# A change to a kernel

A Trainium2 kernel in Tile for eight cores. Each change is traced through the code before it is run; then its result is given, and at the end why.

## The inputs

From the reference program:

~~~python
kernel_name = 'mk_adj_preln_d1_adj_r2_481446'
_drawn_inputs = setup_float32
def setup_float32(seed: int=0):
    np.random.seed(seed)
    _w = jnp.asarray
    def _rec_inputs():
        import jax
        import jax.numpy as jnp
        _gk = jax.random.key(0)
        x = 7.22e-05 + 1 * jax.random.normal(jax.random.fold_in(_gk, 1), (64, 128, 1024), jnp.float32)
        _a = jax.random.bernoulli(jax.random.fold_in(_gk, 2), 0.125, (128, 128))
        _a = jnp.logical_or(_a, jnp.swapaxes(_a, -1, -2))
        _a = jnp.logical_or(_a, jnp.eye(128, dtype=bool))
        _af = _a.astype(jnp.float32)
        _af = _af * jax.random.uniform(jax.random.fold_in(_gk, 3), (128, 128), jnp.float32, 0.05, 0.27663)
        adj = _af
        return (x, adj)
    x, adj = _rec_inputs()
    def _L0_gnn_setup():
        import jax, jax.numpy as jnp
        import numpy as np
        N, B, T = (1024, 16, 128)
        key = jax.random.key(0)
        k1, k2, k3, k4 = jax.random.split(key, 4)
        x = jax.random.normal(k1, (B, T, N), dtype=jnp.float32)
        weight = jax.random.normal(k2, (T, T), dtype=jnp.float32) * (1.0 / np.sqrt(T))
        bias = jax.random.normal(k3, (T,), dtype=jnp.float32) * 0.01
        u = jax.random.uniform(k4, (N * N, 2), dtype=jnp.float32, minval=1e-06, maxval=1.0 - 1e-06)
        gumbel = -jnp.log(-jnp.log(u))
        return {'x': x, 'weight': weight, 'bias': bias, 'gumbel': gumbel}
    _L0_gnn_all = _L0_gnn_setup()
    _L0_gnn_in = {k: v for k, v in _L0_gnn_all.items() if k in ('bias', 'gumbel')}
    del _L0_gnn_all
    return {'x': x, 'adj': adj, 'L0_gnn_bias': _L0_gnn_in['bias'], 'L0_gnn_gumbel': _L0_gnn_in['gumbel']}
def setup_float32(seed=0):
    import zlib
    import numpy as np
    out = dict(_drawn_inputs(seed))
    spreads = {}
    factors = {'L0_gnn_bias': 8.0, 'L0_gnn_gumbel': 3.781}
    for name, (base, spread) in spreads.items():
        noise = np.random.default_rng([zlib.crc32(name.encode()), seed]).standard_normal(out[name].shape)
        drawn = base * np.exp(spread * noise) if base else spread * noise
        out[name] = jnp.asarray(drawn.astype(out[name].dtype))
    for name, factor in factors.items():
        out[name] = (out[name] * factor).astype(out[name].dtype)
    return out
def setup_inputs():
    return {k: jnp.asarray(v).astype(jnp.bfloat16) for k, v in setup_float32(0).items()}
~~~

## The kernel

This version passes the check below.

~~~python
from concourse import mybir
import concourse.bass as bass
from concourse.libnrt import ArmIdentity, get_dma_mask_from_physical
BF = mybir.dt.bfloat16
F32 = mybir.dt.float32
F16 = mybir.dt.float16
OP = mybir.AluOpType
ACT = mybir.ActivationFunctionType
ET = mybir.EngineType
GROUPS = [list(range(8))]
B, T, N, NB, NA = 8, 128, 1024, 8, 4
PACK = 2048.0
ROUND = 1.5 * 2.0 ** 34
def input_shard_spec():
    return {"x": (("core_a", "core_b", "hbm"), None, None)}
def _rank_map():
    table = {}
    for k in range(128):
        arm = ArmIdentity(k, n=128)
        table[arm.logical] = arm.pa
    return table
def kernel(tc, ins, outs):
    nc = tc.nc
    out = outs[0]
    x, wt, bias, gum = ins["x"], ins["adj"], ins["L0_gnn_bias"], ins["L0_gnn_gumbel"]
    phys = _rank_map()
    def pieces(b):
        n = (4, 4, 2, 2, 2, 1, 1, 1)[b]
        return [(i * N // n, (i + 1) * N // n) for i in range(n)]
    def n_sem(bs):
        return sum(len(pieces(b)) for b in bs)
    def links(rs):
        return sum(
            bin(get_dma_mask_from_physical(phys[r].phys, phys[0].phys)).count("1") for r in rs
        )
    ov = out[:, :, :].rearrange("(r b) t n -> b t r n", b=B)
    near_r, far_r, all_r = (1, 4), (4, 8), (1, 8)
    def own(b, lo, hi):
        nc.sync.dma_start(out=out[b][:, lo:hi], in_=xt[b][:, lo:hi])
    def others(oc, sem, slot, b, lo, hi, rr):
        src = slot[:, rr[0] - 1:rr[1] - 1, lo:hi]
        oc.wait_inc(sem, links(range(*rr)), acquire=[src])
        nc.sync.dma_start(out=ov[b][:, rr[0]:rr[1], lo:hi], in_=src)
    def ship(oc, bs, slot, sems, entry):
        for arm in tc.SwitchCoreId([ET.Pool], n=128):
            me = arm.logical % 8
            if me == 0:
                oc.wait_entry_barrier(synchronizes=entry)
                continue
            to = phys[arm.logical - me]
            mask = get_dma_mask_from_physical(arm.pa.phys, to.phys)
            for b in bs:
                for lo, hi in pieces(b):
                    oc.remote_dma(
                        slot(b)[:, me - 1, lo:hi], xt[b][:, lo:hi],
                        remote_sem=sems[b, lo][0 if me < 4 else 1],
                        pid=to.pnc, routing_id=to.rid, dma_engine_mask=mask,
                    )
    keep = tc.sbuf_pool(name="keep", bufs=1)
    keep_p = keep.__enter__()
    psum = tc.psum_pool(name="psum", bufs=4)
    psum_p = psum.__enter__()
    def bank(shape=(128, 512), dt=F32):
        return psum_p.tile(list(shape), dt, name="ps", tag="ps")
    def xbank():
        return psum_p.tile([128, 512], F32, name="px", tag="px")
    xt = [keep_p.tile([128, N], BF, name=f"x{b}") for b in range(B)]
    xw = keep_p.tile([128, NB, B, 128], BF, name="xw")
    wg = [keep_p.tile([128, 8, 256], BF, name=f"wg{q}") for q in range(4)]
    dvg = keep_p.tile([128, 8], F32, name="dvg")
    dbg = keep_p.tile([128, 8, 128], BF, name="dbg")
    bias_s = keep_p.tile([128, 1], BF, name="bias_s")
    bias_f = keep_p.tile([128, 1], F32, name="bias_f")
    wk = [keep_p.tile([128, 256], BF, name=f"wk{q}") for q in range(4)]
    ident = keep_p.tile([128, 128], BF, name="ident")
    ones_b = keep_p.tile([128, 128], BF, name="ones_b")
    recv_a = keep_p.tile([128, NA, 7, N], BF, name="recv_a")
    fin_pool = tc.sbuf_pool(name="fin", bufs=2)
    fin = fin_pool.__enter__()
    pro = tc.sbuf_pool(name="pro", bufs=1)
    pro_p = pro.__enter__()
    def sb(name, shape, dt=BF):
        return pro_p.tile(list(shape), dt, name=name)
    part = sb("part", [128, 8, 128])
    e1 = sb("e1", [128, 8, 128])
    xn_own = sb("xn_own", [128, 128])
    xn = sb("xn", [128, 8, 128])
    dp = sb("dp", [128, 8], F32)
    dvb = sb("dvb", [128, 8])
    dpg = sb("dpg", [128, 8, 8], F32)
    g_own = [sb(f"g_own{q}", [128, 128], F16) for q in range(4)]
    g = [sb(f"g{q}", [128, 8, 128], F16) for q in range(4)]
    w_s = sb("w_s", [128, 128])
    for b in range(B):
        nc.sync.dma_start(out=xt[b][:], in_=x[b])
    nc.sync.dma_start(out=w_s[:], in_=wt[:, :])
    eps_t = sb("eps_t", [128, 1], F32)
    tiny_t = sb("tiny_t", [128, 1], F32)
    warm = sb("warm", [128, 1], F32)
    nc.vector.memset(eps_t[:], 1e-5)
    nc.vector.memset(tiny_t[:], 1e-30)
    nc.scalar.activation(warm[:], eps_t[:], ACT.Abs_reciprocal_sqrt)
    nident = sb("nident", [128, 128])
    big = sb("big", [128, 128])
    unround_t = sb("unround_t", [128, 1], F32)
    nc.vector.memset(unround_t[:], -ROUND / PACK)
    nc.vector.memset(ones_b[:], 1.0)
    def eye(t, v):
        nc.gpsimd.memset(t, 0.0)
        nc.gpsimd.affine_select(
            out=t, in_=t, pattern=[[-1, 128]], compare_op=OP.not_equal,
            fill=v, base=0, channel_multiplier=1,
        )
    with tc.collective(
        replica_groups=GROUPS,
        shared_outs=[e1[:], xn[:], *[t[:] for t in g], *[w[:] for w in wg], dpg[:], recv_a[:]],
        sems=12 + 4 + n_sem(range(NA)),
    ) as cc:
      with tc.manual_schedule(engines={ET.PE, ET.Activation, ET.DVE, ET.Pool}):
        s = cc.sems
        pid = nc.partition_id()
        grow = sb("grow", [128, N, 2])
        gcol = sb("gcol", [128, NB, 128, 2])
        gv = gum[:, :].rearrange("(i j) c -> i (j c)", j=N)
        nc.sync.dma_start(
            out=grow[:].rearrange("p j c -> p (j c)"), in_=gv[bass.ds(pid * 128, 128), :]
        )
        nc.sync.dma_start(
            out=gcol[:].rearrange("p m j c -> p m (j c)"),
            in_=gv.rearrange("(m p) f -> p m f", p=128)[:, :, bass.ds(pid * 256, 256)],
        )
        nc.sync.dma_start(out=bias_s[:], in_=bias[:].rearrange("(p f) -> p f", f=1))
        eye(ident[:], 1.0)
        eye(nident[:], -1.0)
        eye(big[:], PACK)
        h = [sb(f"h{b}", [128, N]) for b in range(B)]
        wb = [sb(f"wb{b}", [128, 128]) for b in range(B)]
        diag = [sb(f"diag{b}", [128, 128]) for b in range(B)]
        spans = ((0, 224), (224, 512), (512, 736), (736, 1024))
        pavg = [bank((128, hi - lo)) for lo, hi in spans]
        negm = sb("negm", [128, B], F32)
        ssq = sb("ssq", [128, B], F32)
        rstd = sb("rstd", [128, B], F32)
        piv = sb("piv", [128, 2, 2], F32)
        stats = sb("stats", [128, 2, 6], F32)
        mv = sb("mv", [128, 2], F32)
        junk_v = sb("junk_v", [128, N])
        junk_a = sb("junk_a", [128, N])
        pend = []
        def xw_mm(b):
            for c in range(2):
                pxw = xbank()
                for mm in range(4):
                    m = c * 4 + mm
                    nc.tensor.matmul(
                        pxw[:, mm * 128:(mm + 1) * 128], h[b][:, m * 128:(m + 1) * 128], wb[b][:],
                        start=True, stop=True,
                    )
                pend.append((b, c, pxw))
        def xw_evac(n, eng=None):
            for _ in range(n):
                b, c, pxw = pend.pop(0)
                o, i = xw[:, c * 4:c * 4 + 4, b, :], pxw[:].rearrange("p (m o) -> p m o", m=4)
                if eng is nc.vector:
                    nc.vector.tensor_copy(o, i)
                else:
                    nc.scalar.copy(o, i)
        def col(t, b):
            return t[:, b:b + 1]
        def scaled(dst, src, b):
            nc.gpsimd.tensor_tensor(dst, src, col(rstd, b).to_broadcast([128, 128]), OP.mult)
        def total(b):
            nc.vector.tensor_scalar(
                junk_v[:], xt[b][:], -1.0 / N, 0.0, OP.mult, OP.add, accum_out=col(negm, b)
            )
        def square(b, shift):
            nc.scalar.activation(
                junk_a[:], xt[b][:], ACT.Square, bias=shift, accum_out=col(ssq, b)
            )
        def relu(b):
            nc.vector.tensor_scalar(h[b][:], xt[b][:], col(negm, b), 0.0, OP.add, OP.max)
        def root(s0, s1):
            nc.scalar.activation(
                rstd[:, s0:s1], ssq[:, s0:s1], ACT.Abs_reciprocal_sqrt, bias=eps_t[:], scale=1.0 / N
            )
        def avg_mm(b):
            for ps, (lo, hi) in zip(pavg, spans):
                nc.tensor.matmul(
                    ps[:], diag[b][:], h[b][:, lo:hi], start=(b == 1), stop=(b == 7)
                )
        d_row = sb("d_row", [128, N], F32)
        def keep_warm(n, src, ps):
            for _ in range(n):
                nc.tensor.matmul(ps[:], ident[:], src, start=True, stop=True)
        keep_warm(12, xt[0][:, 0:512], xbank())
        for b in range(2):
            nc.vector.tensor_scalar(piv[:, 0, b:b + 1], xt[b][:, 0:1], -1.0, None, OP.mult)
            square(b, piv[:, 0, b:b + 1])
            total(b)
            if b == 0:
                nc.gpsimd.tensor_scalar(h[0][:], xt[0][:], negm[:, 0:1], 0.0, OP.add, OP.max)
        nc.vector.tensor_tensor(piv[:, 1, :], piv[:, 0, :], negm[:, 0:2], OP.subtract)
        total(2)
        nc.vector.tensor_tensor(piv[:, 0, :], piv[:, 1, :], piv[:, 1, :], OP.mult)
        relu(1)
        nc.vector.scalar_tensor_tensor(
            ssq[:, 0:2], piv[:, 0, :], -float(N), ssq[:, 0:2], OP.mult, OP.add
        )
        nc.vector.tensor_scalar(ssq[:, 0:2], ssq[:, 0:2], 0.0, None, OP.max)
        total(3)
        square(2, col(negm, 2))
        root(0, 2)
        square(3, col(negm, 3))
        nc.vector.bn_stats(stats[:, 0, :], xt[4][:, 0:512])
        total(5)
        square(5, col(negm, 5))
        nc.vector.bn_stats(stats[:, 1, :], xt[4][:, 512:1024])
        total(6)
        root(2, 4)
        square(6, col(negm, 6))
        nc.vector.bn_aggr(mv[:], stats[:].rearrange("p k f -> p (k f)"))
        relu(2)
        nc.vector.tensor_scalar(col(ssq, 4), mv[:, 1:2], float(N), None, OP.mult)
        nc.vector.tensor_scalar(col(negm, 4), mv[:, 0:1], -1.0, None, OP.mult)
        total(7)
        root(4, 7)
        square(7, col(negm, 7))
        root(7, 8)
        relu(3)
        relu(4)
        relu(5)
        relu(6)
        relu(7)
        nc.vector.tensor_scalar(diag[7][:], ident[:], col(rstd, 7), None, OP.mult)
        for b in range(2):
            scaled(diag[b][:], ident[:], b)
        for b in range(2):
            scaled(wb[b][:], w_s[:], b)
        for b in range(2, 7):
            scaled(diag[b][:], ident[:], b)
        for b in range(2, 5):
            scaled(wb[b][:], w_s[:], b)
        for b in (1, 0):
            avg_mm(b)
        for b in range(2):
            xw_mm(b)
        for b in range(2, 8):
            avg_mm(b)
        pf = part[:].rearrange("p s f -> p (s f)")
        for i, (lo, hi) in enumerate(spans):
            (nc.scalar.copy if i % 2 else nc.vector.tensor_copy)(pf[:, lo:hi], pavg[i][:])
        inc = cc.remote_dma_broadcast_einops(
            e1[:], part[:], remote_sem=s[0], rearrange="R p S f -> S p R f"
        )
        cc.wait_inc(s[0], inc, acquire=[e1[:]])
        nc.gpsimd.tensor_tensor(d_row[:], grow[:, :, 1], grow[:, :, 0], OP.subtract)
        thr_row = sb("thr_row", [128, N], F32)
        pts = []
        for c in range(2):
            pt = bank()
            for mm in range(4):
                m = c * 4 + mm
                o = pt[:, mm * 128:(mm + 1) * 128]
                nc.tensor.matmul(o, gcol[:, m, :, 1], ident[:], start=True, stop=False)
                nc.tensor.matmul(o, gcol[:, m, :, 0], nident[:], start=False, stop=True)
            pts.append(pt)
        xw_evac(4)
        xw_mm(2)
        pa = bank([128, 128])
        for r in range(8):
            nc.tensor.matmul(pa[:], ident[:], e1[:, r, :], start=(r == 0), stop=(r == 7))
        sq = sb("sq", [128, 128])
        nrm = sb("nrm", [128, 128], F32)
        nc.scalar.activation(sq[:], pa[:], ACT.Square)
        pss = bank([128, 128])
        nc.tensor.matmul(pss[:], ones_b[:], sq[:], start=True, stop=True)
        nc.scalar.activation(nrm[:], pss[:], ACT.Abs_reciprocal_sqrt, bias=tiny_t[:])
        nc.vector.scalar_tensor_tensor(xn_own[:], nrm[:], 1.0 / 64e-12, pa[:], OP.min, OP.mult)
        inc = cc.remote_dma_broadcast_einops(
            xn[:], xn_own[:], remote_sem=s[1], repeat="R p f -> S p R f"
        )
        cc.wait_inc(s[1], inc, acquire=[xn[:]])
        nc.gpsimd.tensor_copy(bias_f[:], bias_s[:])
        for b in range(5, 8):
            scaled(wb[b][:], w_s[:], b)
        for c in range(2):
            nc.vector.tensor_tensor(
                thr_row[:, c * 512:(c + 1) * 512], d_row[:, c * 512:(c + 1) * 512], pts[c][:], OP.min
            )
        sl = thr_row[:, bass.ds(pid * 128, 128)]
        nc.vector.scalar_tensor_tensor(sl, ident[:], -1e30, sl, OP.mult, OP.add)
        xw_mm(3)
        xw_evac(2)
        xw_mm(4)
        xw_evac(4)
        nm_row = sb("nm_row", [128, N])
        adj = sb("adj", [128, N])
        nm_col = sb("nm_col", [128, NB, 128], F16)
        cnt = sb("cnt", [128, 6], F32)
        pcs = [bank() for _ in range(2)]
        pks = [bank() for _ in range(2)]
        pns = [xbank() for _ in range(2)]
        for c in range(2):
            nc.tensor.matmul(
                pcs[c][:], xn_own[:],
                xn[:, c * 4:c * 4 + 4, :].rearrange("p r f -> p (r f)"), start=True, stop=True,
            )
        keep_warm(1, h[2][:, 0:512], pks[0])
        for q in range(4):
            o = q % 2 * 256
            sl = slice(q * 256, q * 256 + 256)
            nc.vector.scalar_tensor_tensor(
                nm_row[:, sl], pcs[q // 2][:, o:o + 256], 1.0, thr_row[:, sl],
                OP.mult, OP.is_gt, accum_out=cnt[:, q:q + 1],
            )
        for q in range(4):
            pq = pks[q % 2][:, q // 2 * 128:q // 2 * 128 + 128]
            for c, w in enumerate((nident, big)):
                lo = (q * 2 + c) * 128
                nc.tensor.matmul(pq, w[:], nm_row[:, lo:lo + 128], start=(c == 0), stop=(c == 1))
            nc.scalar.copy(g_own[q][:], pq)
            inc = cc.remote_dma_broadcast_einops(
                g[q][:], g_own[q][:], remote_sem=s[2 + q], repeat="R p f -> S p R f"
            )
            cc.wait_inc(s[2 + q], inc, acquire=[g[q][:]])
            for m in (q * 2, q * 2 + 1):
                nc.tensor.matmul(
                    pns[q // 2][:, m % 4 * 128:m % 4 * 128 + 128],
                    nm_row[:, m * 128:m * 128 + 128], ident[:], start=True, stop=True,
                )
            if q == 2:
                nc.scalar.copy(
                    nm_col[:, 0:4, :], pns[0][:].rearrange("p (m f) -> p m f", m=4)
                )
        nc.scalar.copy(nm_col[:, 4:8, :], pns[1][:].rearrange("p (m f) -> p m f", m=4))
        xw_mm(5)
        xw_evac(2)
        nc.vector.tensor_reduce(cnt[:, 4:5], cnt[:, 0:4], mybir.AxisListType.X, OP.add)
        nc.vector.tensor_scalar(cnt[:, 5:6], cnt[:, 4:5], 1.0, -1e30, OP.is_le, OP.mult)
        for c in range(2):
            sl = slice(c * 512, c * 512 + 512)
            nc.vector.scalar_tensor_tensor(
                adj[:, sl], pcs[c][:], cnt[:, 5:6], d_row[:, sl], OP.add, OP.is_gt
            )
        sent = iter(s[7:12])
        def send_w(q, lo=0, hi=256):
            sem = next(sent)
            inc = cc.remote_dma_broadcast_einops(
                wg[q][:, :, lo:hi], wk[q][:, lo:hi], remote_sem=sem, repeat="R p f -> S p R f"
            )
            cc.wait_inc(sem, inc, acquire=[wg[q][:, :, lo:hi]])
        second = [sb(f"second{q}", [128, 128], F32) for q in range(4)]
        csq = [sb(f"csq{q}", [128, 256]) for q in range(4)]
        def weigh(q, lo, hi):
            nc.vector.tensor_tensor(
                wk[q][:, lo:hi], csq[q][:, lo:hi], adj[:, q * 256 + lo:q * 256 + hi], OP.mult
            )
        for q in range(4):
            pc = bank((128, 128))
            for r in range(8):
                nc.tensor.matmul(
                    pc[:], nm_col[:, r, :], g[q][:, r, :], start=(r == 0), stop=(r == 7)
                )
            first_m = sb(f"first{q}", [128, 128], F32)
            nc.vector.tensor_scalar(second[q][:], pc[:], PACK / 4, ROUND, OP.add, OP.add)
            if q in (1, 3):
                weigh(q - 1, 128, 256)
            nc.vector.scalar_tensor_tensor(
                first_m[:], second[q][:], ROUND, pc[:], OP.subtract, OP.subtract
            )
            if q in (1, 3):
                weigh(q - 1, 0, 128)
            if q == 1:
                send_w(0)
            if q == 2:
                weigh(1, 0, 256)
                send_w(1, 0, 128)
            nc.scalar.activation(
                csq[q][:, 128:256], second[q][:], ACT.Square, bias=unround_t[:], scale=1.0 / PACK
            )
            nc.scalar.activation(csq[q][:, 0:128], first_m[:], ACT.Square)
        weigh(3, 128, 256)
        weigh(3, 0, 128)
        xw_mm(6)
        xw_mm(7)
        pd = bank([128, 8])
        for k in range(NB):
            nc.tensor.matmul(
                pd[:, k:k + 1], wk[k // 2][:, (k % 2) * 128:(k % 2) * 128 + 128], ones_b[:, 0:1],
                start=True, stop=True,
            )
        nc.vector.tensor_copy(dp[:], pd[:])
        inc = cc.remote_dma_broadcast_einops(dpg[:], dp[:], remote_sem=s[6], repeat="R p f -> S p R f")
        cc.wait_inc(s[6], inc, acquire=[dpg[:]])
        send_w(1, 128, 256)
        for q in range(2, 4):
            send_w(q)
        keep_warm(4, nm_row[:, 0:512], bank())
        xw_evac(3)
        dd = sb("dd", [128, 4, 8], F32)
        nc.vector.tensor_reduce(
            dd[:, 0, :], dpg[:].rearrange("p r k -> p k r"), mybir.AxisListType.X, OP.add
        )
        nc.vector.tensor_scalar(dd[:, 1, :], dd[:, 0, :], 1.0, None, OP.max)
        nc.scalar.activation(dd[:, 2, :], dd[:, 1, :], ACT.Abs_reciprocal_sqrt)
        nc.vector.tensor_scalar(dd[:, 3, :], dd[:, 0, :], 1.0, None, OP.min)
        nc.vector.tensor_tensor(dvg[:], dd[:, 2, :], dd[:, 3, :], OP.mult)
        nc.vector.tensor_tensor(dvb[:], dd[:, 2, :], dd[:, 3, :], OP.mult)
        nc.gpsimd.tensor_tensor(
            xw[:, 7, 0], xw[:, 7, 0], dvg[:, 7:8].to_broadcast([128, 128]), OP.mult
        )
        for m in range(5):
            nc.vector.tensor_scalar(xw[:, m, 0], xw[:, m, 0], dvg[:, m:m + 1], None, OP.mult)
        for m in range(5, NB - 1):
            nc.scalar.activation(xw[:, m, 0], xw[:, m, 0], ACT.Copy, scale=dvg[:, m:m + 1])
        def part_mm(po, b, lo, hi, ms=range(8)):
            for q in range(lo // 256, hi // 256):
                for m in ms:
                    nc.tensor.matmul(
                        po[:, q * 256 - lo:q * 256 - lo + 256],
                        xw[:, m, b, :], wg[q][:, m, :],
                        start=(m == ms[0]), stop=(m == ms[-1]),
                    )
        def finish(po, b, lo, hi):
            tmp = fin.tile([128, 512], F32, name="tmp")
            nc.vector.tensor_tensor(
                tmp[:, 0:hi - lo], po[:, 0:hi - lo],
                dbg[:, lo // 128:hi // 128, :].rearrange("p r f -> p (r f)"), OP.mult,
            )
            xs = xt[b][:, lo:hi]
            nc.vector.scalar_tensor_tensor(xs, tmp[:, 0:hi - lo], bias_f[:], xs, OP.add, OP.add)
        def cuts(b):
            n = 256 if b < 2 else 512
            return [(lo, lo + n) for lo in range(0, N, n)]
        first = [(0, q * 256, q * 256 + 256) for q in range(4)]
        banks = {}
        dbb = [bank() for _ in range(2)]
        def spread(r0, r1):
            c = r0 // 4
            for r in range(r0, r1):
                nc.tensor.matmul(
                    dbb[c][:, (r - c * 4) * 128:(r - c * 4 + 1) * 128],
                    dvb[:, r:r + 1].to_broadcast([128, 128]), ident[:], start=True, stop=True,
                )
            o = (r0 - c * 4) * 128
            nc.scalar.copy(
                dbg[:, r0:r1, :].rearrange("p r f -> p (r f)"), dbb[c][:, o:o + (r1 - r0) * 128]
            )
        spread(0, 2)
        for i, p in enumerate(first):
            banks[p] = bank() if i < 2 else xbank()
            part_mm(banks[p], *p, ms=(0, 5, 1, 7, 2, 6, 3, 4) if i == 0 else range(8))
            finish(banks[p], *p)
            if i == 0:
                spread(2, 4)
                spread(4, 8)
                xw_evac(1)
        for b0, b1 in ((1, 2), (2, 4), (4, 8)):
            for m in range(NB):
                v = xw[:, m, b0:b1].rearrange("p b o -> p (b o)")
                nc.scalar.activation(v, v, ACT.Copy, scale=dvg[:, m:m + 1])
        for b in range(1, B):
            for i, (lo, hi) in enumerate(cuts(b)):
                po = bank() if i % 2 else xbank()
                part_mm(po, b, lo, hi)
                finish(po, b, lo, hi)
      it = iter(cc.sems[12:])
      sems = {
          (b, lo): [next(it), next(it)] if b == 0 else [next(it)] * 2
          for b in range(NA) for lo, _ in pieces(b)
      }
      ship(cc, range(NA), lambda b: recv_a[:, b], sems, [recv_a[:]])
      with tc.If(pid == 0):
          ps = pieces(0)
          own(0, *ps[0])
          for i, p in enumerate(ps):
              others(cc, sems[0, p[0]][0], recv_a[:, 0], 0, *p, near_r)
              if i < 3:
                  own(0, *ps[i + 1])
              others(cc, sems[0, p[0]][1], recv_a[:, 0], 0, *p, far_r)
          for b in range(1, NA):
              for lo, hi in pieces(b):
                  own(b, lo, hi)
                  others(cc, sems[b, lo][0], recv_a[:, b], b, lo, hi, all_r)
    pro.__exit__(None, None, None)
    rpool = tc.sbuf_pool(name="rpool", bufs=1)
    rp = rpool.__enter__()
    recv_b = rp.tile([128, B - NA, 7, N], BF, name="recv_b")
    rest = range(NA, B)
    with tc.collective(replica_groups=GROUPS, shared_outs=[recv_b[:]], sems=n_sem(rest), stream="out") as oc:
        it = iter(oc.sems)
        sems = {(b, lo): [next(it)] * 2 for b in rest for lo, _ in pieces(b)}
        ship(oc, rest, lambda b: recv_b[:, b - NA], sems, [recv_b[:]])
        with tc.If(pid == 0):
            for b in rest:
                for lo, hi in pieces(b):
                    own(b, lo, hi)
                    others(oc, sems[b, lo][0], recv_b[:, b - NA], b, lo, hi, all_r)
    rpool.__exit__(None, None, None)
    fin_pool.__exit__(None, None, None)
    psum.__exit__(None, None, None)
    keep.__exit__(None, None, None)
~~~

## The check

Each version is built for the chip and then run in the instruction-level simulator with its race detector on. The run must end, and the outputs must be finite and agree with the reference within bounds. A version can fail by a data race, a semaphore race, a deadlock, NaN or inf, wrong values, a read of memory that it has not written, or a refusal by the build. The simulator fills memory that was never written with NaN and refuses most reads of bytes that still belong to an earlier tile. Tile gives a tile its slot at its first write; tiles of one tag take their slots in the order in which the code first writes them, while other ready work may be reordered; a deadlock over slots is found when the kernel is built.

## Change 1, to the kernel above

~~~diff
--- before.py
+++ after.py
@@ -68,10 +68,10 @@
     xw = keep_p.tile([128, NB, B, 128], BF, name="xw")
     wg = [keep_p.tile([128, 8, 256], BF, name=f"wg{q}") for q in range(4)]
     dvg = keep_p.tile([128, 8], F32, name="dvg")
-    dbg = keep_p.tile([128, 8, 128], BF, name="dbg")
+    dbg = keep_p.tile([128, N], BF, name="dbg")
     bias_s = keep_p.tile([128, 1], BF, name="bias_s")
     bias_f = keep_p.tile([128, 1], F32, name="bias_f")
-    wk = [keep_p.tile([128, 256], BF, name=f"wk{q}") for q in range(4)]
+    wk = keep_p.tile([128, N], BF, name="wk")
     ident = keep_p.tile([128, 128], BF, name="ident")
     ones_b = keep_p.tile([128, 128], BF, name="ones_b")
     recv_a = keep_p.tile([128, NA, 7, N], BF, name="recv_a")
@@ -81,15 +81,16 @@
     pro_p = pro.__enter__()
     def sb(name, shape, dt=BF):
         return pro_p.tile(list(shape), dt, name=name)
-    part = sb("part", [128, 8, 128])
-    e1 = sb("e1", [128, 8, 128])
+    part = sb("part", [128, 2, 8, 64])
+    e1 = sb("e1", [128, 2, 8, 64])
     xn_own = sb("xn_own", [128, 128])
-    xn = sb("xn", [128, 8, 128])
+    xn = sb("xn", [128, 2, 8, 64])
     dp = sb("dp", [128, 8], F32)
     dvb = sb("dvb", [128, 8])
     dpg = sb("dpg", [128, 8, 8], F32)
-    g_own = [sb(f"g_own{q}", [128, 128], F16) for q in range(4)]
-    g = [sb(f"g{q}", [128, 8, 128], F16) for q in range(4)]
+    pack = ((0, 128), (256, 128), (512, 128), (768, 64), (896, 64))
+    g_own = [sb(f"g_own{lo}", [128, n], F16) for lo, n in pack]
+    g = [sb(f"g{lo}", [128, 8, n], F16) for lo, n in pack]
     w_s = sb("w_s", [128, 128])
     for b in range(B):
         nc.sync.dma_start(out=xt[b][:], in_=x[b])
@@ -114,7 +115,7 @@
     with tc.collective(
         replica_groups=GROUPS,
         shared_outs=[e1[:], xn[:], *[t[:] for t in g], *[w[:] for w in wg], dpg[:], recv_a[:]],
-        sems=12 + 4 + n_sem(range(NA)),
+        sems=15 + 4 + n_sem(range(NA)),
     ) as cc:
       with tc.manual_schedule(engines={ET.PE, ET.Activation, ET.DVE, ET.Pool}):
         s = cc.sems
@@ -122,13 +123,17 @@
         grow = sb("grow", [128, N, 2])
         gcol = sb("gcol", [128, NB, 128, 2])
         gv = gum[:, :].rearrange("(i j) c -> i (j c)", j=N)
-        nc.sync.dma_start(
-            out=grow[:].rearrange("p j c -> p (j c)"), in_=gv[bass.ds(pid * 128, 128), :]
-        )
-        nc.sync.dma_start(
-            out=gcol[:].rearrange("p m j c -> p m (j c)"),
-            in_=gv.rearrange("(m p) f -> p m f", p=128)[:, :, bass.ds(pid * 256, 256)],
-        )
+        gt = gv.rearrange("(m p) f -> p m f", p=128)
+        for i in range(2):
+            nc.sync.dma_start(
+                out=grow[i * 64:i * 64 + 64].rearrange("p j c -> p (j c)"),
+                in_=gv[i * 512:i * 512 + 512][bass.ds(pid * 64, 64), :],
+            )
+        for i in range(2):
+            nc.sync.dma_start(
+                out=gcol[:, :, i * 64:i * 64 + 64, :].rearrange("p m j c -> p m (j c)"),
+                in_=gt[:, :, i * 1024:i * 1024 + 1024][:, :, bass.ds(pid * 128, 128)],
+            )
         nc.sync.dma_start(out=bias_s[:], in_=bias[:].rearrange("(p f) -> p f", f=1))
         eye(ident[:], 1.0)
         eye(nident[:], -1.0)
@@ -136,7 +141,7 @@
         h = [sb(f"h{b}", [128, N]) for b in range(B)]
         wb = [sb(f"wb{b}", [128, 128]) for b in range(B)]
         diag = [sb(f"diag{b}", [128, 128]) for b in range(B)]
-        spans = ((0, 224), (224, 512), (512, 736), (736, 1024))
+        spans = ((0, 192), (192, 512), (512, 704), (704, 1024))
         pavg = [bank((128, hi - lo)) for lo, hi in spans]
         negm = sb("negm", [128, B], F32)
         ssq = sb("ssq", [128, B], F32)
@@ -147,13 +152,22 @@
         junk_v = sb("junk_v", [128, N])
         junk_a = sb("junk_a", [128, N])
         pend = []
+        def owned(t, r):
+            return t[:, r * 128:r * 128 + 128]
+        def natural(t, lo, hi):
+            v = t[:].rearrange("p (r h i) -> p h r i", r=8, h=2)
+            return v if hi - lo == N else v[:, lo // 512, lo % 512 // 64:(hi - 1) % 512 // 64 + 1, :]
+        def split(ap, n):
+            if n == N:
+                return ap.rearrange("p (h r i) -> p h r i", h=2, r=8)
+            return ap.rearrange("p (r i) -> p r i", i=64)
         def xw_mm(b):
             for c in range(2):
                 pxw = xbank()
                 for mm in range(4):
                     m = c * 4 + mm
                     nc.tensor.matmul(
-                        pxw[:, mm * 128:(mm + 1) * 128], h[b][:, m * 128:(m + 1) * 128], wb[b][:],
+                        pxw[:, mm * 128:(mm + 1) * 128], owned(h[b], m), wb[b][:],
                         start=True, stop=True,
                     )
                 pend.append((b, c, pxw))
@@ -178,7 +192,9 @@
                 junk_a[:], xt[b][:], ACT.Square, bias=shift, accum_out=col(ssq, b)
             )
         def relu(b):
-            nc.vector.tensor_scalar(h[b][:], xt[b][:], col(negm, b), 0.0, OP.add, OP.max)
+            nc.vector.tensor_scalar(
+                natural(h[b], 0, N), split(xt[b][:], N), col(negm, b), 0.0, OP.add, OP.max
+            )
         def root(s0, s1):
             nc.scalar.activation(
                 rstd[:, s0:s1], ssq[:, s0:s1], ACT.Abs_reciprocal_sqrt, bias=eps_t[:], scale=1.0 / N
@@ -186,7 +202,7 @@
         def avg_mm(b):
             for ps, (lo, hi) in zip(pavg, spans):
                 nc.tensor.matmul(
-                    ps[:], diag[b][:], h[b][:, lo:hi], start=(b == 1), stop=(b == 7)
+                    ps[:], diag[b][:], natural(h[b], lo, hi), start=(b == 1), stop=(b == 7)
                 )
         d_row = sb("d_row", [128, N], F32)
         def keep_warm(n, src, ps):
@@ -198,7 +214,9 @@
             square(b, piv[:, 0, b:b + 1])
             total(b)
             if b == 0:
-                nc.gpsimd.tensor_scalar(h[0][:], xt[0][:], negm[:, 0:1], 0.0, OP.add, OP.max)
+                nc.gpsimd.tensor_scalar(
+                    natural(h[0], 0, N), split(xt[0][:], N), negm[:, 0:1], 0.0, OP.add, OP.max
+                )
         nc.vector.tensor_tensor(piv[:, 1, :], piv[:, 0, :], negm[:, 0:2], OP.subtract)
         total(2)
         nc.vector.tensor_tensor(piv[:, 0, :], piv[:, 1, :], piv[:, 1, :], OP.mult)
@@ -246,14 +264,16 @@
             xw_mm(b)
         for b in range(2, 8):
             avg_mm(b)
-        pf = part[:].rearrange("p s f -> p (s f)")
+        pf = part[:].rearrange("p h s f -> p (h s f)")
         for i, (lo, hi) in enumerate(spans):
             (nc.scalar.copy if i % 2 else nc.vector.tensor_copy)(pf[:, lo:hi], pavg[i][:])
-        inc = cc.remote_dma_broadcast_einops(
-            e1[:], part[:], remote_sem=s[0], rearrange="R p S f -> S p R f"
-        )
-        cc.wait_inc(s[0], inc, acquire=[e1[:]])
-        nc.gpsimd.tensor_tensor(d_row[:], grow[:, :, 1], grow[:, :, 0], OP.subtract)
+            if i % 2:
+                c = i // 2
+                inc = cc.remote_dma_broadcast_einops(
+                    e1[:, c], part[:, c], remote_sem=s[c], rearrange="R p S f -> S p R f"
+                )
+                cc.wait_inc(s[c], inc, acquire=[e1[:, c]])
+        nc.vector.tensor_tensor(d_row[:], grow[:, :, 1], grow[:, :, 0], OP.subtract)
         thr_row = sb("thr_row", [128, N], F32)
         pts = []
         for c in range(2):
@@ -264,35 +284,38 @@
                 nc.tensor.matmul(o, gcol[:, m, :, 1], ident[:], start=True, stop=False)
                 nc.tensor.matmul(o, gcol[:, m, :, 0], nident[:], start=False, stop=True)
             pts.append(pt)
-        xw_evac(4)
-        xw_mm(2)
-        pa = bank([128, 128])
-        for r in range(8):
-            nc.tensor.matmul(pa[:], ident[:], e1[:, r, :], start=(r == 0), stop=(r == 7))
-        sq = sb("sq", [128, 128])
-        nrm = sb("nrm", [128, 128], F32)
-        nc.scalar.activation(sq[:], pa[:], ACT.Square)
-        pss = bank([128, 128])
-        nc.tensor.matmul(pss[:], ones_b[:], sq[:], start=True, stop=True)
-        nc.scalar.activation(nrm[:], pss[:], ACT.Abs_reciprocal_sqrt, bias=tiny_t[:])
-        nc.vector.scalar_tensor_tensor(xn_own[:], nrm[:], 1.0 / 64e-12, pa[:], OP.min, OP.mult)
-        inc = cc.remote_dma_broadcast_einops(
-            xn[:], xn_own[:], remote_sem=s[1], repeat="R p f -> S p R f"
-        )
-        cc.wait_inc(s[1], inc, acquire=[xn[:]])
+        xw_evac(2)
+        def threshold(c):
+            sl = slice(c * 512, c * 512 + 512)
+            nc.vector.tensor_tensor(thr_row[:, sl], d_row[:, sl], pts[c][:], OP.min)
+            ps = slice(c * 64, c * 64 + 64)
+            own = thr_row[ps, sl][:, bass.ds(pid * 64, 64)]
+            nc.vector.scalar_tensor_tensor(own, ident[ps, ps], -1e30, own, OP.mult, OP.add)
+        threshold(0)
+        sq = sb("sq", [128, 2, 64])
+        nrm = sb("nrm", [128, 2, 64], F32)
+        pas = [bank((128, 128)) for _ in range(2)]
+        for c in range(2):
+            pa, pss = pas[c][:, 0:64], pas[c][:, 64:128]
+            for r in range(8):
+                nc.tensor.matmul(pa, ident[:], e1[:, c, r, :], start=(r == 0), stop=(r == 7))
+            nc.scalar.activation(sq[:, c], pa, ACT.Square)
+            nc.tensor.matmul(pss, ones_b[:], sq[:, c], start=True, stop=True)
+            nc.scalar.activation(nrm[:, c], pss, ACT.Abs_reciprocal_sqrt, bias=tiny_t[:])
+            mine = xn_own[:, c * 64:c * 64 + 64]
+            nc.vector.scalar_tensor_tensor(mine, nrm[:, c], 1.0 / 64e-12, pa, OP.min, OP.mult)
+            inc = cc.remote_dma_broadcast_einops(
+                xn[:, c], mine, remote_sem=s[2 + c], repeat="R p f -> S p R f"
+            )
+            cc.wait_inc(s[2 + c], inc, acquire=[xn[:, c]])
+        threshold(1)
         nc.gpsimd.tensor_copy(bias_f[:], bias_s[:])
         for b in range(5, 8):
             scaled(wb[b][:], w_s[:], b)
-        for c in range(2):
-            nc.vector.tensor_tensor(
-                thr_row[:, c * 512:(c + 1) * 512], d_row[:, c * 512:(c + 1) * 512], pts[c][:], OP.min
-            )
-        sl = thr_row[:, bass.ds(pid * 128, 128)]
-        nc.vector.scalar_tensor_tensor(sl, ident[:], -1e30, sl, OP.mult, OP.add)
+        xw_mm(2)
+        xw_evac(2)
         xw_mm(3)
         xw_evac(2)
-        xw_mm(4)
-        xw_evac(4)
         nm_row = sb("nm_row", [128, N])
         adj = sb("adj", [128, N])
         nm_col = sb("nm_col", [128, NB, 128], F16)
@@ -300,41 +323,48 @@
         pcs = [bank() for _ in range(2)]
         pks = [bank() for _ in range(2)]
         pns = [xbank() for _ in range(2)]
-        for c in range(2):
+        def send_g(j):
+            lo, n = pack[j]
+            pq = pks[j % 2][:, j // 2 * 128:j // 2 * 128 + n]
+            for c, w in enumerate((nident, big)):
+                nc.tensor.matmul(
+                    pq, w[:], natural(nm_row, lo + c * n, lo + c * n + n), start=(c == 0), stop=(c == 1)
+                )
+            nc.scalar.copy(g_own[j][:], pq)
+            inc = cc.remote_dma_broadcast_einops(
+                g[j][:], g_own[j][:], remote_sem=s[4 + j], repeat="R p f -> S p R f"
+            )
+            cc.wait_inc(s[4 + j], inc, acquire=[g[j][:]])
+        def turn(c):
+            for r in range(4):
+                nc.tensor.matmul(
+                    pns[c][:, r * 128:r * 128 + 128], owned(nm_row, c * 4 + r), ident[:],
+                    start=True, stop=True,
+                )
+            o, i = nm_col[:, c * 4:c * 4 + 4, :], pns[c][:].rearrange("p (m f) -> p m f", m=4)
+            (nc.vector.tensor_copy if c else nc.scalar.copy)(o, i)
+        def cos_mm(c):
             nc.tensor.matmul(
-                pcs[c][:], xn_own[:],
-                xn[:, c * 4:c * 4 + 4, :].rearrange("p r f -> p (r f)"), start=True, stop=True,
-            )
-        keep_warm(1, h[2][:, 0:512], pks[0])
+                pcs[c][:], xn_own[:], xn[:, c].rearrange("p r f -> p (r f)"), start=True, stop=True
+            )
         for q in range(4):
             o = q % 2 * 256
             sl = slice(q * 256, q * 256 + 256)
+            if q == 0:
+                cos_mm(0)
             nc.vector.scalar_tensor_tensor(
-                nm_row[:, sl], pcs[q // 2][:, o:o + 256], 1.0, thr_row[:, sl],
+                natural(nm_row, q * 256, q * 256 + 256), split(pcs[q // 2][:, o:o + 256], 256), 1.0,
+                split(thr_row[:, sl], 256),
                 OP.mult, OP.is_gt, accum_out=cnt[:, q:q + 1],
             )
-        for q in range(4):
-            pq = pks[q % 2][:, q // 2 * 128:q // 2 * 128 + 128]
-            for c, w in enumerate((nident, big)):
-                lo = (q * 2 + c) * 128
-                nc.tensor.matmul(pq, w[:], nm_row[:, lo:lo + 128], start=(c == 0), stop=(c == 1))
-            nc.scalar.copy(g_own[q][:], pq)
-            inc = cc.remote_dma_broadcast_einops(
-                g[q][:], g_own[q][:], remote_sem=s[2 + q], repeat="R p f -> S p R f"
-            )
-            cc.wait_inc(s[2 + q], inc, acquire=[g[q][:]])
-            for m in (q * 2, q * 2 + 1):
-                nc.tensor.matmul(
-                    pns[q // 2][:, m % 4 * 128:m % 4 * 128 + 128],
-                    nm_row[:, m * 128:m * 128 + 128], ident[:], start=True, stop=True,
-                )
-            if q == 2:
-                nc.scalar.copy(
-                    nm_col[:, 0:4, :], pns[0][:].rearrange("p (m f) -> p m f", m=4)
-                )
-        nc.scalar.copy(nm_col[:, 4:8, :], pns[1][:].rearrange("p (m f) -> p m f", m=4))
-        xw_mm(5)
+            send_g(q)
+            if q == 0:
+                cos_mm(1)
+        turn(0)
+        turn(1)
+        send_g(4)
         xw_evac(2)
+        xw_mm(4)
         nc.vector.tensor_reduce(cnt[:, 4:5], cnt[:, 0:4], mybir.AxisListType.X, OP.add)
         nc.vector.tensor_scalar(cnt[:, 5:6], cnt[:, 4:5], 1.0, -1e30, OP.is_le, OP.mult)
         for c in range(2):
@@ -342,67 +372,64 @@
             nc.vector.scalar_tensor_tensor(
                 adj[:, sl], pcs[c][:], cnt[:, 5:6], d_row[:, sl], OP.add, OP.is_gt
             )
-        sent = iter(s[7:12])
+        sent = iter(s[10:15])
         def send_w(q, lo=0, hi=256):
             sem = next(sent)
             inc = cc.remote_dma_broadcast_einops(
-                wg[q][:, :, lo:hi], wk[q][:, lo:hi], remote_sem=sem, repeat="R p f -> S p R f"
+                wg[q][:, :, lo:hi], wk[:, q * 256 + lo:q * 256 + hi], remote_sem=sem, repeat="R p f -> S p R f"
             )
             cc.wait_inc(sem, inc, acquire=[wg[q][:, :, lo:hi]])
-        second = [sb(f"second{q}", [128, 128], F32) for q in range(4)]
-        csq = [sb(f"csq{q}", [128, 256]) for q in range(4)]
-        def weigh(q, lo, hi):
-            nc.vector.tensor_tensor(
-                wk[q][:, lo:hi], csq[q][:, lo:hi], adj[:, q * 256 + lo:q * 256 + hi], OP.mult
-            )
-        for q in range(4):
-            pc = bank((128, 128))
+        csq = sb("csq", [128, N])
+        def weigh(lo, hi):
+            nc.vector.tensor_tensor(wk[:, lo:hi], csq[:, lo:hi], adj[:, lo:hi], OP.mult)
+        for j, (lo, n) in enumerate(pack):
+            pc = bank((128, 128))[:, 0:n]
             for r in range(8):
                 nc.tensor.matmul(
-                    pc[:], nm_col[:, r, :], g[q][:, r, :], start=(r == 0), stop=(r == 7)
-                )
-            first_m = sb(f"first{q}", [128, 128], F32)
-            nc.vector.tensor_scalar(second[q][:], pc[:], PACK / 4, ROUND, OP.add, OP.add)
-            if q in (1, 3):
-                weigh(q - 1, 128, 256)
+                    pc, nm_col[:, r, :], g[j][:, r, :], start=(r == 0), stop=(r == 7)
+                )
+            second, first_m = sb(f"second{j}", [128, n], F32), sb(f"first{j}", [128, n], F32)
+            plo, pn = pack[j - 1]
+            nc.vector.tensor_scalar(second[:], pc, PACK / 4, ROUND, OP.add, OP.add)
+            if j:
+                weigh(plo + pn, plo + 2 * pn)
             nc.vector.scalar_tensor_tensor(
-                first_m[:], second[q][:], ROUND, pc[:], OP.subtract, OP.subtract
-            )
-            if q in (1, 3):
-                weigh(q - 1, 0, 128)
-            if q == 1:
+                first_m[:], second[:], ROUND, pc, OP.subtract, OP.subtract
+            )
+            if j:
+                weigh(plo, plo + pn)
+            if j == 1:
                 send_w(0)
-            if q == 2:
-                weigh(1, 0, 256)
+            if j == 2:
                 send_w(1, 0, 128)
             nc.scalar.activation(
-                csq[q][:, 128:256], second[q][:], ACT.Square, bias=unround_t[:], scale=1.0 / PACK
-            )
-            nc.scalar.activation(csq[q][:, 0:128], first_m[:], ACT.Square)
-        weigh(3, 128, 256)
-        weigh(3, 0, 128)
-        xw_mm(6)
-        xw_mm(7)
+                csq[:, lo + n:lo + 2 * n], second[:], ACT.Square, bias=unround_t[:], scale=1.0 / PACK
+            )
+            nc.scalar.activation(csq[:, lo:lo + n], first_m[:], ACT.Square)
+        weigh(lo + n, lo + 2 * n)
+        weigh(lo, lo + n)
+        xw_evac(2)
+        xw_mm(5)
         pd = bank([128, 8])
-        for k in range(NB):
+        for k in range(2 * NB):
             nc.tensor.matmul(
-                pd[:, k:k + 1], wk[k // 2][:, (k % 2) * 128:(k % 2) * 128 + 128], ones_b[:, 0:1],
-                start=True, stop=True,
+                pd[k // 8 * 64:k // 8 * 64 + 64, k % 8:k % 8 + 1], wk[:, k * 64:k * 64 + 64],
+                ones_b[:, 0:1], start=True, stop=True,
             )
         nc.vector.tensor_copy(dp[:], pd[:])
-        inc = cc.remote_dma_broadcast_einops(dpg[:], dp[:], remote_sem=s[6], repeat="R p f -> S p R f")
-        cc.wait_inc(s[6], inc, acquire=[dpg[:]])
+        inc = cc.remote_dma_broadcast_einops(dpg[:], dp[:], remote_sem=s[9], repeat="R p f -> S p R f")
+        cc.wait_inc(s[9], inc, acquire=[dpg[:]])
         send_w(1, 128, 256)
         for q in range(2, 4):
             send_w(q)
-        keep_warm(4, nm_row[:, 0:512], bank())
-        xw_evac(3)
+        xw_mm(6)
+        keep_warm(3, nm_row[:, 0:512], bank())
+        xw_evac(1)
         dd = sb("dd", [128, 4, 8], F32)
         nc.vector.tensor_reduce(
             dd[:, 0, :], dpg[:].rearrange("p r k -> p k r"), mybir.AxisListType.X, OP.add
         )
-        nc.vector.tensor_scalar(dd[:, 1, :], dd[:, 0, :], 1.0, None, OP.max)
-        nc.scalar.activation(dd[:, 2, :], dd[:, 1, :], ACT.Abs_reciprocal_sqrt)
+        nc.scalar.activation(dd[:, 2, :], dd[:, 0, :], ACT.Abs_reciprocal_sqrt, bias=tiny_t[:])
         nc.vector.tensor_scalar(dd[:, 3, :], dd[:, 0, :], 1.0, None, OP.min)
         nc.vector.tensor_tensor(dvg[:], dd[:, 2, :], dd[:, 3, :], OP.mult)
         nc.vector.tensor_tensor(dvb[:], dd[:, 2, :], dd[:, 3, :], OP.mult)
@@ -425,7 +452,7 @@
             tmp = fin.tile([128, 512], F32, name="tmp")
             nc.vector.tensor_tensor(
                 tmp[:, 0:hi - lo], po[:, 0:hi - lo],
-                dbg[:, lo // 128:hi // 128, :].rearrange("p r f -> p (r f)"), OP.mult,
+                dbg[:, lo:hi], OP.mult,
             )
             xs = xt[b][:, lo:hi]
             nc.vector.scalar_tensor_tensor(xs, tmp[:, 0:hi - lo], bias_f[:], xs, OP.add, OP.add)
@@ -435,26 +462,25 @@
         first = [(0, q * 256, q * 256 + 256) for q in range(4)]
         banks = {}
         dbb = [bank() for _ in range(2)]
-        def spread(r0, r1):
-            c = r0 // 4
-            for r in range(r0, r1):
+        def spread(q):
+            c, r0 = q // 2, q % 2 * 4
+            for r in range(r0, r0 + 4):
                 nc.tensor.matmul(
-                    dbb[c][:, (r - c * 4) * 128:(r - c * 4 + 1) * 128],
-                    dvb[:, r:r + 1].to_broadcast([128, 128]), ident[:], start=True, stop=True,
-                )
-            o = (r0 - c * 4) * 128
-            nc.scalar.copy(
-                dbg[:, r0:r1, :].rearrange("p r f -> p (r f)"), dbb[c][:, o:o + (r1 - r0) * 128]
-            )
-        spread(0, 2)
+                    dbb[c][:, r * 64:r * 64 + 64], dvb[:, r:r + 1].to_broadcast([128, 128]),
+                    ident[:, c * 64:c * 64 + 64], start=True, stop=True,
+                )
+            nc.scalar.copy(dbg[:, q * 256:q * 256 + 256], dbb[c][:, r0 * 64:r0 * 64 + 256])
+        spread(0)
         for i, p in enumerate(first):
-            banks[p] = bank() if i < 2 else xbank()
+            banks[p] = bank()
             part_mm(banks[p], *p, ms=(0, 5, 1, 7, 2, 6, 3, 4) if i == 0 else range(8))
             finish(banks[p], *p)
             if i == 0:
-                spread(2, 4)
-                spread(4, 8)
-                xw_evac(1)
+                for q in range(1, 4):
+                    spread(q)
+                xw_evac(3)
+                xw_mm(7)
+                xw_evac(2)
         for b0, b1 in ((1, 2), (2, 4), (4, 8)):
             for m in range(NB):
                 v = xw[:, m, b0:b1].rearrange("p b o -> p (b o)")
@@ -464,7 +490,7 @@
                 po = bank() if i % 2 else xbank()
                 part_mm(po, b, lo, hi)
                 finish(po, b, lo, hi)
-      it = iter(cc.sems[12:])
+      it = iter(cc.sems[15:])
       sems = {
           (b, lo): [next(it), next(it)] if b == 0 else [next(it)] * 2
           for b in range(NA) for lo, _ in pieces(b)
~~~

### Trace

1. The diff in order.
   - `dbg` and `wk` become flat `[128, N]`.
   - `part`, `e1` and `xn` become `[128, 2, 8, 64]`.
   - `pack` gives five `g`/`g_own` pairs. Collective semaphores go from 12 to 15, plus the rest.
   - `grow` and `gcol` load in halves. `spans` changes to widths 192/320/192/320.
   - `owned`/`natural`/`split` store `h` and `nm_row` owner by owner.
   - The e1 and xn broadcasts go out in halves, and `d_row` moves to VectorE.
   - `threshold`, `send_g`, `turn` and `cos_mm` are new, and the `xw_mm`/`xw_evac` calls are regrouped.
   - `csq`/`wk` become flat, `pd` takes 16 matmuls, the `OP.max` is dropped, `spread(q)` is rewritten and `first` uses only tag `ps`.

2. Node order. Core r now owns nodes h*512 + r*64 + i. `h[b]` places node (h, r, i) at byte column r*128 + h*64 + i, since `relu` writes `natural(h[b], 0, N)` from `split(xt[b][:], N)`, both `[p, 2, 8, 64]`. `owned(h[b], m)` is then core m's 128 nodes with partition h*64+i. Span (192, 512) gives r from 192//64 = 3 to 511//64+1 = 8, so 5*64 = 320 columns, equal to the bank view. Span (704, 1024) gives half 1, r from 3 to 8. No span crosses a half. `b=0` is written by GpSimd in SBUF only, which is legal.

3. Loads. For i=1, `gv[512:1024][ds(pid*64, 64)]` lands on partitions 64..127: rows 512+pid*64+i, the owner order. For `gcol`, columns i*1024+pid*128 for 128 elements are 64 nodes of two values, into 64 j slots. Both halves of each tile are filled before `d_row` and `pts` read them.

4. First exchange. Does either send leave before its half is filled? At i=1, `part[:, 0]` has columns 0:192 from VectorE and 192:512 from ScalarE; at i=3 the second half is likewise complete. Semaphores are s[0] and s[1], each with one send and one wait. `e1[:, c, r, :]` is what `pa` sums, and PE reads it after `acquire=[e1[:, c]]`.

5. Semaphore indices: s[0..1] e1, s[2..3] xn, s[4..8] for five `g`, s[9] `dpg`, s[10:15] weights. `send_w` is called for (0), (1, 0:128), (1, 128:256), (2), (3): five. `cc.sems[15:]` then starts the output, with the four extra for b=0 kept. No two of these broadcasts share one.

6. Threshold. `pts[c]` has partition = own node and free = row m*128+p, natural order, matching `d_row`. The diagonal of own node (c, i) is column c*512+pid*64+i on partition c*64+i. `thr_row[ps, sl][:, ds(pid*64, 64)]` with `ident[ps, ps]` is exactly that. Both SBUF inputs start at partition 0 or 64 together, so the quadrant hazard that the Trainium skill's VectorE page describes does not arise.

7. Normalisation banks. `pa` is columns 0:64 and `pss` 64:128 of one bank. Does `start=True` for `pss` damage `pa`? The Trainium skill's PSUM page says a first matmul clears bits over the bank, not data, and `pa` has already ended its group at r=7. The later VectorE read of `pa` needs `nrm`, which needs `pss`, so it is ordered after PE. `cos_mm` uses both halves of `xn_own` after both have been written.

8. Mask and packing. At q=0, `nm_row` receives natural 0:256, shape `[128, 4, 64]`, from equal shapes. `send_g(0)` reads natural 0:128 and 128:256. At j=3, lo=768 and n=64 read 768:896, written at q=3; j=4 reads 896:1024, also from q=3. `pks[0]` holds j=0, 2, 4 at columns 0, 128, 256, and `pks[1]` holds j=1, 3. The removed `keep_warm` left no column that is read unwritten. `turn` reads owner blocks, which contain both halves, but runs after the q loop, so all are written.

9. The product. `nm_col[:, r, :]` has partition = owner r's node in (h, i) order; `g[j][:, r, :]` has the same partition order. Trip j=0 fills `csq` 0:256 and j=1 weighs 128:256 then 0:128 before `send_w(0)`. Trip j=2 weighs 256:512 before `send_w(1, 0, 128)`. Trip j=4 weighs 768:896, and the tail uses lo=896, n=64 for 960:1024 and 896:960. Every `wk` column is written before the `pd` reads and the remaining sends.

10. Degrees. k=0 writes `pd[0:64, 0]`, k=9 writes `pd[64:128, 1]`, k=15 writes `pd[64:128, 7]`. Is the 64-partition output legal? It starts at 64, a column tile position, with K=128 throughout, so different row tiles never meet in the bank. All 128×8 values are written. Row h*64+i, column r is node (h, r, i), the order of `xw[:, r]`. `spread(3)` uses c=1, r 4..7, columns 256:512, and fills `dbg` 768:1024 with nodes 512+r*64+i. Nonzero degrees are sums of integer squares, at least 1, where the dropped maximum changed nothing.

11. Tag `px`, four slots. b0 and b1 fill four after the warm-up tile; evac 2 frees b0, `xw_mm(2)` takes two; evac frees b1, b3 takes two; evac frees b2, `pns` takes two. `turn` empties `pns`, evac frees b3, b4 enters; evac frees b4, b5 and b6 enter; evac 1+3 frees them before b7. Evacuations are 2+2+2+2+2+1+3+2 = 16, equal to the 16 pushed. Each release precedes the new write without depending on a later PE instruction.

12. Tag `ps`. `pavg` takes four, then `pts` two and `pas` two. First writes then run `pcs[0]`, `pks[0]`, `pcs[1]`, `pks[1]`; `threshold(1)` and the last `xn_own` come first, so all four can be freed. The five `pc` follow freed `pks`/`pcs` slots. At the end the order is warm bank, `dbb[0]`, `banks[0]`, `dbb[1]`, then three more `first` banks. `dbb[0]` is freed by the copy of `spread(1)`, `banks[0]` by `finish`, whose `dbg` 0:256 came from `spread(0)`. No cycle appears.

13. Queue neighbours. `xw_mm(7)` sits on PE behind the first `part_mm` and the spreads; its evacuation on ScalarE follows, before the scaling of blocks 1..7 reads `xw`. `wb[7]` was made on GpSimd long before. `tiny_t` is set at the start. Is a matmul with a strided 3-D moving operand against a 2-D output acceptable? The element counts agree, partitions step by row in dim 0, and each run is contiguous, so nothing in the hardware rules forbids it.

14. Weighing: no fault was met. The riskiest new access is the owner-order addressing that joins `pd`, `xw` and `wg`; `pd[k // 8 * 64:k // 8 * 64 + 64, k % 8:k % 8 + 1]` closes it by producing degrees in the same order. The forecast is a pass, with a small remainder for builder checks on the 3-D moving operands.

Verdict before the run: it passes the check (chance of passing: 88 in 100).

### Result

The version passed the check.

## Why change 1 passed

A near version deadlocked:

~~~text
concourse.bass_interp.DeadlockException: Deadlock detected!
Tile px_614 (needed by I-615, InstMatmult from kernel.py::169) is waiting for a slot of tag 'px' (without tag= or offset=, a tile's tag is its name) of pool 'psum' (bufs=4); all of that tag's slots are held by px_498, px_599, px_604, px_609.
If the tiles on a line above must be live at the same time, raise bufs= for their tag or give some of them another tag.
Core 0, ins I-616, InstMatmult from kernel.py::169 deadlocked waiting for instruction I-615, InstMatmult from kernel.py::169 to start in instruction I-616
[cut]
~~~

From that version to this one:

~~~diff
--- before.py
+++ after.py
@@ -364,6 +364,6 @@
         turn(1)
         send_g(4)
+        xw_evac(2)
         xw_mm(4)
-        xw_evac(2)
         nc.vector.tensor_reduce(cnt[:, 4:5], cnt[:, 0:4], mybir.AxisListType.X, OP.add)
         nc.vector.tensor_scalar(cnt[:, 5:6], cnt[:, 4:5], 1.0, -1e30, OP.is_le, OP.mult)
@@ -409,6 +409,6 @@
         weigh(lo + n, lo + 2 * n)
         weigh(lo, lo + n)
+        xw_evac(2)
         xw_mm(5)
-        xw_mm(6)
         pd = bank([128, 8])
         for k in range(2 * NB):
@@ -423,5 +423,6 @@
         for q in range(2, 4):
             send_w(q)
-        keep_warm(4, nm_row[:, 0:512], bank())
+        xw_mm(6)
+        keep_warm(3, nm_row[:, 0:512], bank())
         xw_evac(1)
         dd = sb("dd", [128, 4, 8], F32)
@@ -472,5 +473,5 @@
         spread(0)
         for i, p in enumerate(first):
-            banks[p] = bank() if i < 2 else xbank()
+            banks[p] = bank()
             part_mm(banks[p], *p, ms=(0, 5, 1, 7, 2, 6, 3, 4) if i == 0 else range(8))
             finish(banks[p], *p)
~~~

The place most easily broken was tag `px`, four slots, shared by the `xw_mm` tiles. Each `xw_mm` writes two, and PE issues in order. In this version `xw_evac(2)` before `xw_mm(5)` empties block 4. Blocks 5 and 6 then hold exactly four slots. `xw_evac(1)` and `xw_evac(3)` free them before `xw_mm(7)`, the second behind spreads that PE has already passed.

The near version had no `xw_evac(2)` there and put `xw_mm(6)` straight after `xw_mm(5)`. Its `xw_evac(1)` freed only one tile of block 4. The message fits this: `px_599`, `px_604`, `px_609` and `px_614` are five apart, one tile plus four matmuls, so likely both tiles of block 5 and both of block 6, with `px_498` likely the second tile of block 4. The next pop, `xw_evac(3)`, sits behind `spread` copies on ScalarE. Those need matmuls that PE issues after `I-615`, so neither side moves.

The rule comes from the message: all slots of a tag held by live tiles block the next first write. The queue order comes from the code.

The trace in hindsight. Step 2's "byte column" is false: r*128 + h*64 + i counts elements, and `h[b]` is bf16 at two bytes each; nothing later rests on that word. Step 11 decided it: its slot walk and its "2+2+2+2+2+1+3+2 = 16" recount correctly against eight `xw_mm` calls of two tiles, and the release it gives block 4 before "b5 and b6 enter" is the one the near version lacked. Step 14 nevertheless ranked owner-order addressing as the riskiest place; step 10 closes that as well. Step 12's order for tag `ps` also recounts. Step 13's doubt about the 3-D moving operand was closed on "nothing in the hardware rules forbids it"; the pass settles that the builder and simulator accept it, while its behaviour on the chip is not run. The near version pops only 14 of 16 tiles; what that would do is not run, because it deadlocked first.

To carry over. When matmul groups and their copies are moved within an in-order queue, count live tiles of each tag at every first write, and check that the freeing copy does not sit behind work that needs a later matmul.
